# A change to a kernel

A Trainium2 kernel in raw Bass. Each change is traced through the code before it is run; then its result is given, and at the end why.

## The inputs

From the reference program:

~~~python
kernel_name = 'mk_gnn_resnorm_d4_gnn_r8_561e7b'
~~~

The reference program's inputs, by name, type and shape:

~~~text
x: float32 [12500, 16]
src: int32 [412500]
dst: int32 [412500]
edge_attr_16: float32 [412500, 16]
edge_type_8: int32 [412500]
L0_gnn_edge_emb: float32 [8, 256]
L0_gnn_w_ih: float32 [48, 16]
L0_gnn_w_hh: float32 [48, 16]
L0_gnn_b_ih: float32 [48]
L0_gnn_b_hh: float32 [48]
L1_gnn_We: float32 [16, 256]
L1_gnn_be: float32 [256]
L1_gnn_bias: float32 [16]
L2_gnn_W1: float32 [8, 16, 16]
L2_gnn_root1: float32 [16, 16]
L2_gnn_b1: float32 [16]
L2_gnn_W2: float32 [8, 16, 16]
L2_gnn_root2: float32 [16, 16]
L2_gnn_b2: float32 [16]
L3_gnn_W1: float32 [64, 32]
L3_gnn_b1: float32 [64]
L3_gnn_W2: float32 [16, 64]
L3_gnn_b2: float32 [16]
~~~

## The kernel

This version passes the check below. Parts that the changes do not touch are left out, as marked.

~~~python
from contextlib import ExitStack, contextmanager
import concourse.bass as bass
import concourse.mybir as mybir
import numpy as np
F32, I32, BF16 = mybir.dt.float32, mybir.dt.int32, mybir.dt.bfloat16
F16, F8 = mybir.dt.float16, mybir.dt.float8e4
ALU = mybir.AluOpType
ACT = mybir.ActivationFunctionType
AX = mybir.AxisListType
P = 128
N_NODES = 12500
N_EDGES = 412500
D = 16
TYPES = 8
BLOCKS = -(-N_NODES // P)
# ... lines 16 to 19 left out
LOAD_GROUPS = -(-REAL_TILES // P)
# ... lines 21 to 24 left out
Q = 4
QUADS = -(-BLOCKS // Q)
C = 5
# ... lines 28 to 34 left out
NT = GROUPS + 1
BATCH = 10
BATCHES = NT // BATCH
# ... lines 38 to 42 left out
ST_SEL = HOTS * P
ST_KIND = ST_SEL + NT * P
ST_CODE = ST_KIND + NT * 8
# ... lines 46 to 52 stand in the diff
XW = D + ONES
AW = D + 1
X3W = 20
HID = 64
EPS = 1e-5
EVEN = "the count is even, and the loop goes by twos"
# ... lines 59 to 63 left out
    sb = lambda name, shape, dt=F32: ctx.enter_context(nc.sbuf_tensor(name, shape, dt))
    m.src_lo = sb("src_lo", [P, TILES], BF16)
    m.src_hi = sb("src_hi", [P, TILES], BF16)
    m.x = sb("x", [P, BLOCKS, XW])
    m.own48 = sb("own48", [P, BLOCKS + 2, 3, D], BF16)
    m.deg = sb("deg", [P, BLOCKS])
# ... lines 70 to 76 left out
    m.iota = sb("iota", [P, P])
    m.iota_b = sb("iota_b", [P, P], BF16)
# ... lines 79 to 84 left out
    m.zeros = sb("zeros", [P, 384])
    m.steps = sb("steps", [1, BLOCKS + 3], I32)
    m.last = sb("last", [1, BLOCKS], I32)
# ... lines 88 to 107 left out
    sb = lambda name, shape, dt=F32: ctx.enter_context(nc.sbuf_tensor(name, shape, dt))
# ... lines 109 to 123 left out
            def _(sp):
                for s in used:
                    sp.sem_clear(s)
def load_and_constants(nc, m, e, a, tables, rec, spills):
    with ExitStack() as ctx:
        sb = lambda name, shape, dt=F32: ctx.enter_context(nc.sbuf_tensor(name, shape, dt))
        pb = lambda name, shape: ctx.enter_context(nc.psum_tensor(name, shape, F32))
# ... lines 131 to 162 left out
        rows_ready, cols_in_psum, cols_taken, w0_in_psum, ends_ready, ends_in_psum, span_ready, span_in_psum = (
            sem(n) for n in ("rows_ready", "cols_in_psum", "cols_taken", "w0_in_psum", "ends_ready", "ends_in_psum",
                             "span_ready", "span_in_psum"))
        dve_step = sem("dve_step0")
        n_w = [0]
        with nc.Block() as block:
            @block.sync
            def _(sp):
                ids = (a["src"], a["dst"], a["edge_type_8"])
                full = (LOAD_GROUPS - 1) * P * P
# ... lines 173 to 239 left out
            def _(act):
                act.wait_ge(zeros_made, 5)
                for out, in_ in small_loads():
                    act.dma_start(out, in_).then_inc(w_in, 16)
                def group(j):
                    act.wait_ge(cols_in_psum, j + 1)
                    field = lambda n: e.fields[:, bass.ds(j * P, P), n:n + 1].squeeze(2)
                    nc.scalar.copy(src_i[:, bass.ds(j * P, P)], ps_t[0][:, :])
                    nc.scalar.copy(field(3), ps_t[0][:, :])
                    nc.scalar.copy(field(1), ps_t[1][:, :])
                    nc.scalar.activation(field(2), ps_t[2][:, :], ACT.Copy, bias=1.0).then_inc(cols_taken, 1)
                with act.Fori(0, LOAD_GROUPS) as j:
                    group(j)
                act.wait_ge(w_in, 16 * n_w[0])
# ... lines 254 to 411 left out
def sort_pass(nc, m, e, attr, rec, stream, tail):
    with ExitStack() as ctx:
        sb = lambda n, shape, dt=F32: ctx.enter_context(nc.sbuf_tensor(f"sort_{n}", shape, dt))
        pb = lambda n, shape: ctx.enter_context(nc.psum_tensor(f"sort_{n}", shape, F32))
# ... lines 416 to 425 left out
        before = sb("before", [P, Q, C, NT])
# ... lines 427 to 437 left out
        made = sb("made", [P, 2, ST_BYTES // 2], BF16)
        spill_f = sb("spill_f", [1, Q])
# ... lines 440 to 445 stand in the diff
        ps_total = ps_count[:, :, :, HALF * C * NT:HALF * C * NT + HALF * NT].rearrange("p a w (q g) -> p a w q g", q=HALF)
        ps_late_all = pb("ps_late", [P, 512])
# ... lines 448 to 461 stand in the diff
        READY = 4 + 2 * C + Q
        ROW_GROUPS = NT // 4
# ... lines 464 to 484 left out
        with nc.Block() as block:
# ... lines 486 to 575 left out
            def _(act):
# ... lines 577 to 583 left out
                def prepare(n):
# ... lines 585 to 590 left out
                    with act.Fori(i0, i1) as i:
                        for q in range(Q):
                            now = tiles(t0[q] + local(i, i0) * C, C)
# ... lines 594 to 629 left out
            def _(pe):
                mm = nc.tensor.matmul
                def count(a):
                    now = bass.ds(a & 1, 1)
                    pe.wait_ge(hot_made, a + 1)
                    pe.wait_ge(taken, a + 1)
                    for w in range(2):
# ... lines 637 to 639 left out
                        for c in range(C):
                            for later in range(c + 1, C):
                                mm(ps_before[:, now, w, :, later, :].squeeze(1), m.ones_b[:, :], one(c), start=False, stop=True,
                                   skip_group_check=True)
                            last = mm(ps_total[:, now, w, :, :].squeeze(1), m.ones_b[:, :], one(c), start=False, stop=c == C - 1,
                                      skip_group_check=True)
# ... lines 646 to 660 left out
                def turn(b, h):
                    pe.wait_ge(codes_made, b + 1)
                    for n in range(GROUPS_ALL):
                        pe.wait_ge(rows_taken, b * GROUPS_ALL + n + 1)
                        if n == 2 * ROW_GROUPS:
                            pe.wait_ge(sel_t_made, b + 1)
                        if n >= 2 * ROW_GROUPS:
                            pe.sem_inc(pe_passed, 1)
                        for k in range(4):
                            j = 4 * (n % ROW_GROUPS) + k
                            if n < 2 * ROW_GROUPS:
                                what = 1 - n // ROW_GROUPS
                                last = mm(ps_rows[:, n & 1, k, :], code[:, h, what, j:j + 1].to_broadcast([P, P]),
                                          m.ident_h[:, :], start=True, stop=True)
                            else:
# ... lines 676 to 688 stand in the diff
                v.memset(hot_all[:, :, :, :], 0.0)
                v.memset(late_wide[:, :], 0.0)
                v.memset(ring[:, :, :, :, :], 1.0).then_inc(ring_made, 1)
# ... lines 692 to 704 left out
                dve.sem_inc(taken, 2)
                dve.sem_inc(rows_taken, 2)
                dve.sem_inc(built, 2)
                def find(i, n):
                    a = i + n
                    now = bass.ds(a & 1, 1)
                    dve.wait_ge(counted, a + 1)
                    dve.wait_ge(keys_ready, a + 1)
                    shape = [P, 2, HALF * C, NT]
                    v.tensor_tensor(hot_all[:, now, :, 0:HALF * C * NT].squeeze(1).rearrange("p w (k g) -> p w k g", g=NT),
                                    keys[:, place_of(i), :, :].squeeze(1).rearrange("p (w q) c -> p w (q c)", w=2)
                                    .unsqueeze(3).to_broadcast(shape),
                                    row[:, :].unsqueeze(1).unsqueeze(1).to_broadcast(shape), ALU.is_equal).then_inc(hot_made, 1)
                def place(i, n):
                    a = i + n
                    now = bass.ds(a & 1, 1)
# ... lines 721 to 736 left out
                    v.tensor_tensor(base[:, :, :].rearrange("p (w q) g -> p w q g", w=2),
                                    base[:, :, :].rearrange("p (w q) g -> p w q g", w=2),
                                    ps_total[:, now, :, :, :].squeeze(1), ALU.add).then_inc(taken, 1)
# ... lines 740 to 768 left out
                    dve.sem_inc(dve_passed, 1)
# ... lines 770 to 773 left out
                def one_quad(n):
# ... lines 775 to 777 left out
                    v.tensor_scalar(row[:, :], m.iota[:, 0:NT], row_first[:, bass.ds(n, 1)], None, ALU.add)\
                        .then_inc(base_made, 1)
                    dve.wait_ge(base_made, n + 1)
                    find(i0, n)
                    with dve.Fori(i0, i1) as i:
# ... lines 783 to 794 stand in the diff
                    v.tensor_tensor(now[:, ST_KIND:ST_CODE].rearrange("p (j t) -> p j t", t=TYPES),
                                    m.iota[:, 1:1 + TYPES].unsqueeze(1).to_broadcast([P, NT, TYPES]),
                                    recb[:, h, :, D + 3:D + 4].to_broadcast([P, NT, TYPES]), ALU.is_equal, saturate=False)
                    dve.wait_ge(rows_taken, b * GROUPS_ALL + ROW_GROUPS + 2)
                    dve.sem_inc(dve_passed, 1)
                    sel_t = now[:, ST_SELT:ST_SELT + NT * P].rearrange("p (j n) -> p j n", n=P)
                    for js in (slice(0, NT - 1), slice(NT - 1, NT)):
                        last = v.tensor_scalar(sel_t[:, js, :], rows_dst[:, js, 0:P], m.node[:, 0:1], None, ALU.is_equal,
                                               saturate=False)
                    last.then_inc(sel_t_made, 1)
                    hot3 = now[:, 0:GROUPS * SPREAD * P].rearrange("p (j k n) -> p j k n", k=SPREAD, n=P)
                    for w in range(3):
                        js = slice(w * THIRD, (w + 1) * THIRD)
                        dve.wait_ge(rows_taken, b * GROUPS_ALL + ROW_GROUPS + ((w + 1) * THIRD + 3) // 4 + 2)
                        dve.sem_inc(dve_passed, 1)
                        for k in range(SPREAD):
                            v.tensor_scalar(hot3[:, js, k, :], rows_code[:, js, :], m.code_of[:, k:k + 1], None, ALU.is_equal,
                                            saturate=False)
                    v.tensor_scalar(now[:, (HOTS - 1) * P:HOTS * P], rows_code[:, SELF, :], m.code_of[:, 0:1], None,
                                    ALU.is_equal, saturate=False).then_inc(codes_used, 1)
                    dve.wait_ge(sel_t_made, b + 1)
                    dve.wait_ge(codes_used, b + 1)
                    dve.sem_inc(built, 1)
                one_quad(0)
                with dve.Fori(0, QUADS - 1) as n:
                    one_quad(n + 1)
                    for q in range(Q):
                        build(n * Q + q, q & 1)
                i0, i1 = all_steps(dve)
                with dve.Fori(i0, i1) as i:
# ... lines 825 to 841 left out
                v.tensor_tensor(spill_sum[1][:, 1:Q], spill_sum[0][:, 1:Q], spill_sum[0][:, 0:Q - 1], ALU.add).then_inc(base_made, 1)
                dve.wait_ge(base_made, QUADS + 5)
                v.tensor_copy(spill_sum[0][:, 0:2], spill_sum[1][:, 0:2])
# ... lines 845 to 850 stand in the diff
        sb = lambda n, shape, dt=F32: ctx.enter_context(nc.sbuf_tensor(f"{name}_{n}", shape, dt))
        pb = lambda n, shape: ctx.enter_context(nc.psum_tensor(f"{name}_{n}", shape, F32))
# ... lines 853 to 856 left out
        outer = sb("outer", [P, cols])
# ... lines 858 to 865 left out
        src_ready, turned, same_made, outer_made, sums_ready, place_made, out_ready, step, passed = (
            sem(n) for n in ("src_ready", "turned", "same_made", "outer_made", "sums_ready", "place_made", "out_ready",
                             "step", "passed"))
        rec_in, landed, added = (m.dma_sem(f"{name}_{n}") for n in ("rec_in", "landed", "added"))
# ... lines 870 to 873 left out
        with nc.Block() as block:
            @block.sync
            def _(sp):
                n = count(sp)
                for q in range(Q):
                    with sp.Fori(n[q], n[q + 1]) as i:
                        sp.wait_ge(out_ready, i + 1)
                        sp.sem_inc(passed, 1)
                        at = nc.s_assert_within((i - n[q]) * P + SLOTS, 0, TRASH, skip_runtime_bounds_check_because=BOUNDED)
                        sp.dma_start(recs[:, :], rec[q][bass.ds(at, P), :]).then_inc(rec_in, 16)
            @block.gpsimd
            def _(pool):
                n = total(pool)
                with pool.Fori(0, n) as i:
                    pool.wait_ge(src_ready, i + 1)
                    pool.sem_inc(passed, 1)
                    nc.gpsimd.indirect_dma_start(
                        out=xg[:, :], out_offset=None, in_=table,
                        in_offset=bass.IndirectOffsetOnAxis(ap=src[:, 0:1], axis=0)).then_inc(landed, 16)
                    pool.wait_ge(out_ready, i + 2)
                    pool.wait_ge(added, i * 16)
                    pool.sem_inc(passed, 1)
                    nc.gpsimd.indirect_dma_start(
                        out=sums, out_offset=bass.IndirectOffsetOnAxis(ap=out_idx[:, 0:1], axis=0),
                        in_=out_rows[:, :], in_offset=None, compute_op=ALU.add).then_inc(added, 16)
                pool.wait_ge(added, n * 16)
            @block.tensor
            def _(pe):
                n = total(pe)
                with pe.Fori(0, n) as i:
                    pe.wait_ge(rec_in, i * 16 + 16)
                    nc.tensor.transpose(rows_d[:, :], recs[:, D + 2:D + 3].to_broadcast([P, P]), m.ident[:, :])\
                        .then_inc(turned, 1)
                    pe.wait_ge(same_made, i + 1)
                    pe.wait_ge(outer_made, i + 1)
                    nc.tensor.matmul(summed[:, :], same[:, :], outer[:, :], start=True, stop=True).then_inc(sums_ready, 1)
            @block.scalar
            def _(act):
                n = total(act)
                with act.Fori(0, n) as i:
                    act.wait_ge(sums_ready, i + 1)
                    act.wait_ge(added, i * 16)
                    act.wait_ge(place_made, i + 1)
                    nc.scalar.copy(out_idx[:, :], place[:, :])
                    nc.scalar.copy(out_rows[:, :], summed[:, :]).then_inc(out_ready, 1)
            @block.vector
            def _(dve):
# ... lines 921 to 924 left out
                with dve.Fori(0, n) as i:
                    dve.wait_ge(rec_in, i * 16 + 16)
                    v.tensor_copy(src[:, :], recs[:, D + 4:D + 5]).then_inc(src_ready, 1)
                    if not by_attr:
                        v.tensor_scalar(outer[:, cols - TYPES:cols], m.iota[:, 1:1 + TYPES], recs[:, D + 3:D + 4], None,
                                        ALU.is_equal).then_inc(step, 1)
# ... lines 931 to 944 left out
                    kinds = recs[:, 0:AW] if by_attr else outer[:, cols - TYPES:cols]
                    v.tensor_tensor(outer[:, 0:wide * D].rearrange("p (w f) -> p w f", f=D),
                                    kinds.unsqueeze(2).to_broadcast([P, wide, D]),
                                    xg[:, :].unsqueeze(1).to_broadcast([P, wide, D]), ALU.mult).then_inc(outer_made, 1)
def kind_pass(nc, m, name, stream, spilled, layer, by_count=None, count=False, weights=(), width=D):
# ... lines 950 to 957 stand in the diff
        sem = ctx.enter_context(stage_semaphores(nc, name))
        chunks_in = [BATCH * SPREAD] * (BATCHES - 1) + [HOTS - (BATCHES - 1) * BATCH * SPREAD]
        hot = [sb(f"hot{q}", [P, chunks_in[q] * P // 2], BF16) for q in range(BATCHES)]
        sel = [sb(f"sel{q}", [P, BATCH * P // 2], BF16) for q in range(BATCHES)]
        kind = [sb(f"kind{q}", [P, BATCH * TYPES // 2], BF16) for q in range(BATCHES)]
        extra = [sb(f"extra{h}", [P, sums_w + TYPES]) for h in range(2)]
        feats = [sb(f"feats{n}", [P, BATCH, 3, D], BF16) for n in range(2)]
        masks = [sb(f"masks{n}", [P, BATCH, TYPES, D], BF16) for n in range(2)]
        full = [sb(f"full{n}", [P, BATCH, cols_all], BF16) for n in range(2)]
# ... lines 967 to 988 stand in the diff
        with nc.Block() as block:
            @block.sync
            def _(sp):
                def load_hot(b, q):
                    at, n = q * BATCH * SPREAD * P // 2, chunks_in[q] * P // 2
                    sp.dma_start(hot[q][:, :], stream[bass.ds(b, 1), :, at:at + n].squeeze(0)).then_inc(hot_in[q], 16)
                def load_sel(b, q):
                    at, n = (ST_SEL + q * BATCH * P) // 2, BATCH * P // 2
# ... lines 997 to 1002 left out
                def next_block(b, b2, h):
                    for q in range(BATCHES):
                        sp.wait_ge(gathered, b * BATCHES + q + 1)
                        sp.sem_inc(passed, 1)
                        load_hot(b2, q)
                        sp.wait_ge(expanded, b * BATCHES + q + 3)
                        sp.sem_inc(passed, 1)
                        load_kind(b2, q)
                        sp.wait_ge(added, b * BATCHES + q + 3)
                        sp.sem_inc(passed, 1)
                        load_sel(b2, q)
                        if q == 0 and h is not None:
                            sp.wait_ge(finished, b + 2)
                            sp.sem_inc(passed, 1)
# ... lines 1017 to 1022 left out
                with nc.Fori(0, BLOCKS - 2, 2, engines=[sp.engine], hint_back_edge=True) as pair:
                    b = nc.s_assert_within(pair, 0, BLOCKS - 4, skip_runtime_bounds_check_because=EVEN)
# ... lines 1025 to 1027 left out
                last = BLOCKS - 1
                for q in range(2):
                    sp.wait_ge(gathered, last * BATCHES + q + 1)
# ... lines 1031 to 1052 stand in the diff
                def gather(b, q, h):
                    now = hots(hot[q])
                    pe.wait_ge(taken, b * BATCHES + q + 1)
                    if q == BATCHES - 1:
                        pe.wait_ge(rows_ready, b + 1)
                    pe.wait_ge(hot_in[q], b * 16 + 16)
                    pe.sem_inc(pe_passed, 1)
                    for n in range(BATCH):
                        j = q * BATCH + n
# ... lines 1062 to 1067 left out
                    last.then_inc(gathered, 1)
                def scatter(b, q, h):
                    now = hots(sel[q])
                    pe.wait_ge(expanded, b * BATCHES + q + 3)
                    pe.wait_ge(sel_in[q], b * 16 + 16)
                    if q == 0:
                        pe.wait_ge(finished, b + 1)
                    pe.sem_inc(pe_passed, 1)
                    for n in range(BATCH):
                        j = q * BATCH + n
                        last = mm(acc[h][:, 0:cols_all], now[:, n * P:(n + 1) * P],
                                  full[q & 1][:, n, :], start=j == 0, stop=j == NT - 1)
                    last.then_inc(added, 1)
                def turn(b):
                    pe.wait_ge(own_made, b + 1)
                    for n, (c, w) in enumerate(chunks):
                        last = nc.tensor.transpose(acc_t[0:w, n, :], own[:, c:c + w], m.ident[:, :])
                    last.then_inc(own_turned, 1)
                def multiply(b):
                    pe.wait_ge(turned_out, b + 1)
# ... lines 1088 to 1103 stand in the diff
                    b = nc.s_assert_within(pair, 0, BLOCKS - 2, skip_runtime_bounds_check_because=EVEN)
                    for h in range(2):
                        gather(b + h, 2, h)
                        scatter(b + h, 0, h)
                        turn(b + h)
                        gather(b + h, 3, h)
                        scatter(b + h, 1, h)
# ... lines 1111 to 1123 stand in the diff
                    kinds = hots(kind[q]).rearrange("p (j t) -> p j t", t=TYPES)
                    act.wait_ge(expanded, b * BATCHES + q + 1)
                    act.wait_ge(kind_in[q], b * 16 + 16)
                    act.sem_inc(act_passed, 1)
                    nc.scalar.copy(masks[q & 1][:, :, :, :], kinds.unsqueeze(3).to_broadcast([P, BATCH, TYPES, D]))
                    act.wait_ge(gathered, b * BATCHES + q + 1)
                    nc.scalar.copy(feats[q & 1][:, :, :, :].rearrange("p j k f -> p (j k f)"), got[q & 1][:, 0:BATCH * 3 * D])\
                        .then_inc(taken, 1)
                def turned(b):
                    act.wait_ge(own_turned, b + 1)
                    for n, (c, w) in enumerate(chunks):
                        last = nc.scalar.copy(own_t[0:w, n, :], acc_t[0:w, n, :])
                    last.then_inc(turned_out, 1)
                def keep(b):
                    act.wait_ge(multiplied, b + 1)
                    nc.scalar.copy(m.r_all[:, bass.ds(b, 1), 0:width].squeeze(1), res[:, :])
                nc.scalar.copy(own_rows[:, 0, :, :], m.own48[:, 0, :, :]).then_inc(rows_ready, 1)
                act.sem_inc(expanded, 2)
                take(0, 0, 0)
                with nc.Fori(0, BLOCKS, 2, engines=[act.engine], hint_back_edge=True) as pair:
                    b = nc.s_assert_within(pair, 0, BLOCKS - 2, skip_runtime_bounds_check_because=EVEN)
                    for h in range(2):
                        take(b + h, 1, h)
                        nc.scalar.copy(own_rows[:, 1 - h, :, :], m.own48[:, bass.ds(b + (h + 1), 1), :, :].squeeze(1))\
                            .then_inc(rows_ready, 1)
# ... lines 1149 to 1154 left out
                keep(BLOCKS)
            @block.vector
            def _(dve):
# ... lines 1158 to 1174 stand in the diff
                    by_kind = sums.rearrange("p (t f) -> p t f", f=D)
                    dve.wait_ge(own_turned, b + 1)
                    v.tensor_copy(own[:, sums_w:sums_w + XW], m.x[:, at, :].squeeze(1))
                    dve.wait_ge(added, b * BATCHES + BATCHES + 2)
                    v.tensor_reduce(by_kind, acc[h][:, 0:cols].rearrange("p (t k f) -> p t f k", k=3, f=D), AX.X, ALU.add)\
# ... lines 1180 to 1186 left out
                    if by_count is not None:
                        v.tensor_tensor(by_kind, by_kind, by_count[:, at, :].squeeze(1).unsqueeze(2).to_broadcast([P, TYPES, D]),
                                        ALU.mult).then_inc(own_made, 1)
                    else:
                        dve.sem_inc(own_made, 1)
                    dve.sem_inc(finished, 1)
                dve.sem_inc(finished, 2)
                v.memset(own[:, :], 0.0).then_inc(own_made, 1)
                dve.wait_ge(own_made, 1)
                expand(0, 0, 0)
                with nc.Fori(0, BLOCKS, 2, engines=[dve.engine], hint_back_edge=True) as pair:
                    b = nc.s_assert_within(pair, 0, BLOCKS - 2, skip_runtime_bounds_check_because=EVEN)
                    for h in range(2):
                        for q in range(1, BATCHES):
# ... lines 1201 to 1212 stand in the diff
        sem = ctx.enter_context(stage_semaphores(nc, name))
        st = [sb(f"st{h}", [P, ST_SEL // 2], BF16) for h in range(2)]
        recb = [sb(f"recb{h}", [P, NT, RW]) for h in range(2)]
        extra = [sb(f"extra{h}", [P, cols]) for h in range(2)]
        dst_lo = [sb(f"dst_lo{h}", [P, NT]) for h in range(2)]
        feats = [sb(f"feats{n}", [P, BATCH, D]) for n in range(2)]
        sel = [sb(f"sel{n}", [P, BATCH, P]) for n in range(2)]
        outer = [sb(f"outer{n}", [P, BATCH, cols]) for n in range(2)]
# ... lines 1221 to 1225 left out
        src_hi, src_lo = sb("src_hi", [P, 2, share]), sb("src_lo", [P, 2, share])
# ... lines 1227 to 1230 left out
        hist = pb("hist", [P, 512])[:, 0:BLOCKS]
        st_in = [m.dma_sem(f"{name}_st_in{h}") for h in range(2)]
        extra_in = [m.dma_sem(f"{name}_extra_in{h}") for h in range(2)]
        (gathered, taken, expanded, added, finished, own_made, own_turned, turned_out, multiplied, lo_made, passed,
         rows_ready, pe_passed, hist_made, hist_summed, src_taken, pool_passed, away_made) = (
            sem(n) for n in ("gathered", "taken", "expanded", "added", "finished", "own_made", "own_turned", "turned_out",
# ... lines 1237 to 1241 left out
        with nc.Block() as block:
            @block.sync
            def _(sp):
# ... lines 1245 to 1254 left out
                with nc.Fori(0, QUADS - 1, engines=[sp.engine], hint_back_edge=True) as n:
                    b = n * Q
                    for k in range(Q):
                        sp.wait_ge(added, (b + k) * BATCHES + BATCHES + 2)
# ... lines 1259 to 1266 left out
            def _(pool):
                g = nc.gpsimd
                with nc.Fori(0, BLOCKS, 2, engines=[pool.engine], hint_back_edge=True) as pair:
                    b = nc.s_assert_within(pair, 0, BLOCKS - 2, skip_runtime_bounds_check_because=EVEN)
                    for h in range(2):
                        now = bass.ds((b + h) * share + first_tile, share)
                        pool.wait_ge(hist_made, b + h + 1)
                        g.tensor_copy(src_hi[:, h, :], m.src_hi[:, now]).then_inc(src_taken, 1)
                        g.tensor_copy(src_lo[:, h, :], m.src_lo[:, now]).then_inc(src_taken, 1)
            @block.tensor
            def _(pe):
                mm = nc.tensor.matmul
                def histogram(b, h):
                    pe.wait_ge(hist_made, b + 3)
                    for n in range(share):
                        last = mm(hist[:, :], ends1[h][:, n, BLOCKS:], ends1[h][:, n, 0:BLOCKS], start=False, stop=False,
                                  skip_group_check=True)
                    last.then_inc(hist_summed, 1)
                def gather(b, q, h):
                    now = hots(h)
# ... lines 1287 to 1340 left out
                mm(hist[:, :], m.zeros[:, 0:P], m.zeros[:, 0:BLOCKS], start=False, stop=True,
                   skip_group_check=True).then_inc(multiplied, 1)
# ... lines 1343 to 1374 left out
            def _(dve):
# ... lines 1376 to 1379 left out
                def expand(b, q, h):
                    js = slice(q * BATCH, (q + 1) * BATCH)
                    shape = [P, BATCH, AW, D]
# ... lines 1383 to 1422 left out
        step = sem("step")
        with nc.Block() as block:
            @block.vector
            def _(dve):
                v = nc.vector
                x = m.x[:, :, 0:D]
                if first:
                    v.memset(m.x3[:, :, :], 0.0)
                    v.memset(m.own48[:, BLOCKS:BLOCKS + 2, :, :], 0.0)
                v.tensor_copy(m.own48[:, 0:BLOCKS, 0, :], x).then_inc(step, 1)
                dve.wait_ge(step, 1)
                v.tensor_tensor(rest[:, :, :], x, m.own48[:, 0:BLOCKS, 0, :], ALU.subtract).then_inc(step, 1)
                v.tensor_tensor(m.own48[:, 0:BLOCKS, 1, :], x, m.own48[:, 0:BLOCKS, 0, :], ALU.subtract).then_inc(step, 1)
                dve.wait_ge(step, 3)
                v.tensor_tensor(m.own48[:, 0:BLOCKS, 2, :], rest[:, :, :], m.own48[:, 0:BLOCKS, 1, :], ALU.subtract).then_inc(step, 1)
                dve.wait_ge(step, 4)
def node_pass(nc, m, name, body, table_out=None):
    with ExitStack() as ctx:
        sb = lambda n, shape, dt=F32: ctx.enter_context(nc.sbuf_tensor(f"{name}_{n}", shape, dt))
# ... lines 1442 to 1444 left out
        step, to_act, from_act, x_ready = (sem(n) for n in ("step", "to_act", "from_act", "x_ready"))
# ... lines 1446 to 1474 left out
            def _(act):
                for n, (func, out, in_) in enumerate(asked):
                    act.wait_ge(to_act, n + 1)
                    nc.scalar.activation(out, in_, func).then_inc(from_act, 1)
            @block.sync
            def _(sp):
                if table_out is not None:
                    sp.wait_ge(x_ready, 1)
                    sp.dma_start(table_out.rearrange("(b p) f -> p b f", p=P), m.x[:, :, 0:D]).then_inc(x_out, 16)
                    sp.wait_ge(x_out, 16)
# ... lines 1485 to 1488 left out
        def _(dve):
            nc.vector.tensor_copy(m.x3[:, :, 0:D], m.x[:, :, 0:D])
            nc.vector.tensor_scalar(keep[:, :, :], m.r[:, :, 0:D], 0.0, None, ALU.max).then_inc(h_ready, 1)
            dve.wait_ge(h_ready, 1)
            nc.vector.tensor_copy(m.x[:, :, 0:D], keep[:, :, :]).then_inc(h_ready, 1)
        @block.sync
        def _(sp):
            sp.wait_ge(h_ready, 2)
            sp.dma_start(table_out.rearrange("(b p) f -> p b f", p=P), m.x[:, :, 0:D]).then_inc(h_out, 16)
            sp.wait_ge(h_out, 16)
# ... lines 1499 to 1501 left out
        step, to_act, from_act = (sem(n) for n in ("step", "to_act", "from_act"))
# ... lines 1503 to 1506 left out
            def _(dve):
                v = nc.vector
                v.tensor_reduce(t[:, :], m.cnt[:, :, :], AX.X, ALU.add).then_inc(step, 1)
                dve.wait_ge(step, 1)
                v.tensor_tensor(t[:, :], t[:, :], m.deg[:, :], ALU.add).then_inc(step, 1)
                dve.wait_ge(step, 2)
                v.tensor_scalar(t[:, :], t[:, :], 1e-5, None, ALU.max).then_inc(to_act, 1)
                dve.wait_ge(from_act, 1)
                v.reciprocal(m.deg[:, :], m.deg[:, :]).then_inc(step, 1)
                dve.wait_ge(step, 3)
                v.tensor_copy(m.x3[:, :, D:D + 1].squeeze(2), m.deg[:, :])
                v.tensor_copy(m.x3[:, :, 0:D], m.x[:, :, 0:D]).then_inc(step, 1)
            @block.scalar
            def _(act):
                act.wait_ge(to_act, 1)
                nc.scalar.activation(m.deg[:, :], t[:, :], ACT.Sqrt).then_inc(from_act, 1)
            @block.sync
            def _(sp):
                sp.wait_ge(step, 4)
                sp.dma_start(table3.rearrange("(b p) f -> p b f", p=P), m.x3[:, :, :]).then_inc(out_done, 16)
                sp.wait_ge(out_done, 16)
def spill_sheaf_pass(nc, m, rec, table, sums):
    with ExitStack() as ctx:
        sb = lambda n, shape, dt=F32: ctx.enter_context(nc.sbuf_tensor(f"x4_{n}", shape, dt))
        pb = lambda n, shape: ctx.enter_context(nc.psum_tensor(f"x4_{n}", shape, F32))
# ... lines 1532 to 1559 left out
        ones_made, ids_ready, idx_ready, turned, x_ready, hid_in_psum, hid_ready, v_ready, same_made, msg_made, sums_ready, \
            place_made, out_ready, step, passed = (
                sem(n) for n in ("ones_made", "ids_ready", "idx_ready", "turned", "x_ready", "hid_in_psum", "hid_ready", "v_ready",
                                 "same_made", "msg_made", "sums_ready", "place_made", "out_ready", "step", "passed"))
        rec_in, landed, added = (m.dma_sem(f"x4_{n}") for n in ("rec_in", "landed", "added"))
# ... lines 1565 to 1567 left out
        with nc.Block() as block:
            @block.sync
            def _(sp):
                n = [0] + [sp.value_load(m.spill[0:1, k:k + 1], min_val=1, max_val=TILES * Q) for k in range(1, Q + 1)]
                for k in range(Q):
                    with nc.Fori(n[k], n[k + 1], engines=[sp.engine], hint_back_edge=True) as i:
                        sp.wait_ge(out_ready, i + 1)
                        sp.sem_inc(passed, 1)
                        at = nc.s_assert_within((i - n[k]) * P + SLOTS, 0, TRASH, skip_runtime_bounds_check_because=BOUNDED)
                        sp.dma_start(recs[:, :], rec[k][bass.ds(at, P), :]).then_inc(rec_in, 16)
            @block.gpsimd
            def _(pool):
                n = total(pool)
                with nc.Fori(0, n, engines=[pool.engine], hint_back_edge=True) as i:
                    pool.wait_ge(idx_ready, i + 1)
                    pool.sem_inc(passed, 1)
                    for k in range(2):
                        nc.gpsimd.indirect_dma_start(
                            out=xg[:, k, :], out_offset=None, in_=table,
                            in_offset=bass.IndirectOffsetOnAxis(ap=idx[:, k:k + 1], axis=0)).then_inc(landed, 16)
                    pool.wait_ge(out_ready, i + 2)
                    pool.wait_ge(added, i * 32)
                    pool.sem_inc(passed, 1)
                    for k in range(2):
                        nc.gpsimd.indirect_dma_start(
                            out=sums[k], out_offset=bass.IndirectOffsetOnAxis(ap=out_idx[:, k:k + 1], axis=0),
                            in_=out_rows[:, k, :], in_offset=None, compute_op=ALU.add).then_inc(added, 16)
                pool.wait_ge(added, n * 32)
            @block.tensor
            def _(pe):
                mm, tr = nc.tensor.matmul, nc.tensor.transpose
# ... lines 1599 to 1618 left out
            def _(act):
                n = total(act)
                act.wait_ge(ones_made, 1)
                with nc.Fori(0, n, engines=[act.engine], hint_back_edge=True) as i:
                    act.wait_ge(turned, i + 1)
                    nc.scalar.copy(x_t[0:D, :, :], ps_x[0:D, 0:2, :]).then_inc(x_ready, 1)
                    act.wait_ge(hid_in_psum, i + 1)
                    nc.scalar.activation(hid[:, :], ps_h, ACT.Relu).then_inc(hid_ready, 1)
                    act.wait_ge(sums_ready, i + 1)
                    act.wait_ge(added, i * 32)
                    act.wait_ge(place_made, i + 1)
                    nc.scalar.copy(out_idx[:, :], place[:, :])
                    nc.scalar.copy(out_rows[:, :, :], summed).then_inc(out_ready, 1)
# ... lines 1632 to 1682 left out
def slot_sheaf_pass(nc, m, stream, tail):
# ... lines 1684 to 1687 left out
    NS = NT // SUB
    SET = (0, 1, 2, 0, 1)
    with ExitStack() as ctx:
        sb = lambda n, shape, dt=F32: ctx.enter_context(nc.sbuf_tensor(f"sheaf_{n}", shape, dt))
        pb = lambda n, shape: ctx.enter_context(nc.psum_tensor(f"sheaf_{n}", shape, F32))
# ... lines 1693 to 1748 left out
        with nc.Block() as block:
# ... lines 1750 to 1863 left out
            def _(pe):
                mm = nc.tensor.matmul
                def turn(s_all, s):
                    q, first = s >> 1, (s & 1) * SUB
                    now, own_side = hots(gather[q]), side[s // (NS // 2)]
# ... lines 1869 to 2093 left out
            def _(sp):
                for k in range(2):
                    sp.dma_start(part[k][:, :, :], sums[k][0:NODE_PAD, :].rearrange("(b p) f -> p b f", p=P))\
                        .then_inc(part_in, 16)
                sp.wait_ge(part_in, 32)
# ... lines 2099 to 2110 left out
            def _(sp):
                whole = (BLOCKS - 1) * P
                sp.dma_start(out[0:whole, :].rearrange("(b p) f -> p b f", p=P), m.x[:, 0:BLOCKS - 1, 0:D])\
                    .then_inc(y_done, 16)
                sp.dma_start(out[whole:N_NODES, :], m.x[0:LAST_NODES, BLOCKS - 1, 0:D]).then_inc(y_done, 16)
                sp.wait_ge(y_done, 32)
# ... lines 2117 to 2119 left out
        feats = m.x[:, :, 0:D]
# ... lines 2121 to 2134 left out
        y, feats = tmp[0][:, :, :], m.x[:, :, 0:D]
# ... lines 2136 to 2210 left out
~~~

## The check

Each version is built for the chip and then run in the instruction-level simulator with its race detector on. The run must end, and the outputs must be finite and agree with the reference within bounds. A version can fail by a data race, a semaphore race, a deadlock, NaN or inf, wrong values, a read of memory that it has not written, or a refusal by the build. The simulator fills memory that was never written with NaN and refuses most reads of bytes that still belong to an earlier tile.

## Change 1, to the kernel above

~~~diff
--- before.py
+++ after.py
@@ -46,7 +46,8 @@
 ST_SELT = ST_CODE + NT * 4
 ST_BYTES = ST_SELT + NT * P
 NOWHERE = 1000000.0
-SHARES = (5, 18, 5, 5)
+ATTR_SHARE = 18
+SORT_SHARE = 15
 LOCAL = 4095
 T_BIG = 4096.0
 ONES = 2
@@ -440,6 +441,12 @@
         spill_i = sb("spill_i", [1, Q], I32)
         spill_sum = [sb(f"spill_sum{k}", [1, Q]) for k in range(2)]
         zero_rec = sb("zero_rec", [P, RW])
+        ends_room = m.own48.rearrange("p b k f -> p (b k f)").bitcast(F8)
+        sources = sb("sources", [P, 2, 2, SORT_SHARE], BF16)
+        lo1 = [ends_room[:, h * SORT_SHARE * P:(h + 1) * SORT_SHARE * P].rearrange("p (t n) -> p t n", n=P) for h in range(2)]
+        hi_at = 2 * SORT_SHARE * P
+        hi1 = [ends_room[:, hi_at + h * SORT_SHARE * BLOCKS:hi_at + (h + 1) * SORT_SHARE * BLOCKS]
+               .rearrange("p (t n) -> p t n", n=BLOCKS) for h in range(2)]
         HALF = Q // 2
         ps_count = pb("ps_count", [P, 2, 2, 512])
         ps_before = ps_count[:, :, :, 0:HALF * C * NT].rearrange("p a w (q c g) -> p a w q c g", q=HALF, c=C)
@@ -448,14 +455,16 @@
         ps_late = ps_late_all[:, 0:Q * C].rearrange("p (q c) -> p q c", q=Q)
         ps_late_total = ps_late_all[:, Q * C:Q * C + Q]
         ps_rows = pb("ps_rows", [P, 2, 4, P])
+        ps_hist = pb("ps_hist", [P, 512])
+        hist = ps_hist[:, 0:BLOCKS]
         (keys_ready, fields_ready, idx_ready, scattered, hot_made, counted, taken, late_made, late_counted, step,
          rows_ready, rows_taken, codes_made, built, passed, sp_passed, base_made, ring_made, spill_made,
-         dve_passed, pe_passed, act_passed, sel_t_made, codes_used) = (
+         dve_passed, pe_passed, act_passed, sel_t_made, codes_used, sources_taken, ends_made, ends_summed, hist_done) = (
             sem(n) for n in (
                 "keys_ready", "fields_ready", "idx_ready", "scattered", "hot_made", "counted", "taken", "late_made",
                 "late_counted", "step", "rows_ready", "rows_taken", "codes_made", "built", "passed", "sp_passed",
                 "base_made", "ring_made", "spill_made", "dve_passed", "pe_passed",
-                "act_passed", "sel_t_made", "codes_used"))
+                "act_passed", "sel_t_made", "codes_used", "sources_taken", "ends_made", "ends_summed", "hist_done"))
         landed = [m.dma_sem(f"sort_landed{k}") for k in range(2)]
         attr_in, rec_in, stored, wiped = (m.dma_sem(f"sort_{n}") for n in ("attr_in", "rec_in", "stored", "wiped"))
         LINKS = 14
@@ -676,13 +685,25 @@
                                 last = mm(ps_rows[:, n & 1, k, :], hots(h)[:, ST_SELT + j * P:ST_SELT + (j + 1) * P],
                                           m.ident_b[:, :], start=True, stop=True)
                         last.then_inc(rows_ready, 1)
+                def count_sources(b, h):
+                    pe.wait_ge(ends_made, b + 1)
+                    pe.sem_inc(pe_passed, 1)
+                    for n in range(SORT_SHARE):
+                        last = mm(hist, lo1[h][:, n, :], hi1[h][:, n, :], start=False, stop=False, skip_group_check=True)
+                    last.then_inc(ends_summed, 1)
+                mm(hist, m.zeros[:, 0:P], m.zeros[:, 0:BLOCKS], start=True, stop=False, skip_group_check=True)
+                pe.sem_inc(ends_summed, 2)
                 one_quad(0)
                 with pe.Fori(0, QUADS - 1) as n:
                     one_quad(n + 1)
                     for q in range(Q):
                         turn(n * Q + q, q & 1)
+                        count_sources(n * Q + q, q & 1)
                 for b in range((QUADS - 1) * Q, BLOCKS):
                     turn(b, b & 1)
+                    count_sources(b, b & 1)
+                mm(hist, m.zeros[:, 0:P], m.zeros[:, 0:BLOCKS], start=False, stop=True, skip_group_check=True)\
+                    .then_inc(hist_done, 1)
             @block.vector
             def _(dve):
                 v = nc.vector
@@ -783,12 +804,25 @@
                         find(i + 1, n)
                         place(i, n)
                     dve.sem_inc(taken, 1)
+                def split_sources(b, h):
+                    dve.wait_ge(sources_taken, b + 1)
+                    dve.wait_ge(ends_summed, b + 1)
+                    dve.sem_inc(dve_passed, 1)
+                    for k, (out, w) in enumerate(((hi1, BLOCKS), (lo1, P))):
+                        shape = [P, SORT_SHARE, w]
+                        last = v.tensor_tensor(out[h], sources[:, h, k, :].unsqueeze(2).to_broadcast(shape),
+                                               m.iota[:, 0:w].unsqueeze(1).to_broadcast(shape), ALU.is_equal, saturate=False)
+                    last.then_inc(ends_made, 1)
                 def build(b, h):
                     now = hots(h)
+                    mine = bass.ds(b * SORT_SHARE + ATTR_SHARE * BLOCKS, SORT_SHARE)
+                    v.tensor_copy(sources[:, h, 0, :], m.src_hi[:, mine])
+                    v.tensor_copy(sources[:, h, 1, :], m.src_lo[:, mine]).then_inc(sources_taken, 1)
                     dve.wait_ge(rec_in, b * 16 + 16)
                     v.tensor_copy(code[:, h, 0, :], recb[:, h, :, D + 1:D + 2].squeeze(2))
                     v.tensor_scalar(code[:, h, 1, :], recb[:, h, :, D + 2:D + 3].squeeze(2), m.minus_first[:, bass.ds(b, 1)],
                                     None, ALU.add).then_inc(codes_made, 1)
+                    split_sources(b, h)
                     dve.wait_ge(stored, b * 32 + 32)
                     dve.sem_inc(dve_passed, 1)
                     v.tensor_copy(made[:, h, ST_CODE // 2:ST_SELT // 2].bitcast(F32), recb[:, h, :, D + 1:D + 2].squeeze(2))
@@ -845,6 +879,8 @@
                 v.tensor_tensor(spill_sum[0][:, 2:Q], spill_sum[1][:, 2:Q], spill_sum[1][:, 0:Q - 2], ALU.add).then_inc(base_made, 1)
                 dve.wait_ge(base_made, QUADS + 6)
                 v.tensor_copy(m.spill[:, 1:Q + 1], spill_sum[0][:, :])
+                dve.wait_ge(hist_done, 1)
+                v.tensor_tensor(m.deg[:, :], m.deg[:, :], hist, ALU.add)
 def spill_pass(nc, m, name, rec, table, sums, wide, by_attr):
     cols = wide * D + (0 if by_attr else TYPES)
     with ExitStack() as ctx:
@@ -950,8 +986,6 @@
     cols = TYPES * 3 * D
     cols_all = cols + (TYPES if count else 0)
     sums_w = TYPES * D
-    share = SHARES[layer]
-    first_tile = sum(SHARES[:layer]) * BLOCKS
     with ExitStack() as ctx:
         sb = lambda n, shape, dt=F32: ctx.enter_context(nc.sbuf_tensor(f"{name}_{n}", shape, dt))
         pb = lambda n, shape: ctx.enter_context(nc.psum_tensor(f"{name}_{n}", shape, F32))
@@ -967,22 +1001,18 @@
         own = sb("own", [P, sums_w + XW])
         own_t = sb("own_t", [P, 2, P])
         own_rows = sb("own_rows", [P, 2, 3, D], BF16)
-        hi1 = [sb(f"hi1{h}", [P, share, BLOCKS], BF16) for h in range(2)]
-        lo1 = [sb(f"lo1{h}", [P, share, P], BF16) for h in range(2)]
-        src_hi, src_lo = sb("src_hi", [P, 2, share]), sb("src_lo", [P, 2, share])
         acc = [pb(f"acc{h}", [P, 512]) for h in range(2)]
         got = [pb(f"got{n}", [P, 512]) for n in range(2)]
         acc_t = pb("acc_t", [P, 4, P])
         res = pb("res", [P, 512])[:, 0:width]
-        hist = pb("hist", [P, 512])[:, 0:BLOCKS]
         hot_in = [m.dma_sem(f"{name}_hot_in{q}") for q in range(BATCHES)]
         sel_in = [m.dma_sem(f"{name}_sel_in{q}") for q in range(BATCHES)]
         kind_in = [m.dma_sem(f"{name}_kind_in{q}") for q in range(BATCHES)]
         extra_in = [m.dma_sem(f"{name}_extra_in{h}") for h in range(2)]
-        (gathered, taken, expanded, added, finished, own_made, own_turned, turned_out, multiplied, hist_made, hist_summed,
-         step, passed, src_taken, rows_ready, pe_passed, dve_passed, act_passed) = (
+        (gathered, taken, expanded, added, finished, own_made, own_turned, turned_out, multiplied,
+         step, passed, rows_ready, pe_passed, dve_passed, act_passed) = (
             sem(n) for n in ("gathered", "taken", "expanded", "added", "finished", "own_made", "own_turned", "turned_out",
-                             "multiplied", "hist_made", "hist_summed", "step", "passed", "src_taken", "rows_ready", "pe_passed", "dve_passed", "act_passed"))
+                             "multiplied", "step", "passed", "rows_ready", "pe_passed", "dve_passed", "act_passed"))
         chunks = ((0, sums_w), (sums_w, XW))
         def hots(tile):
             return tile[:, :].bitcast(F8)
@@ -1031,22 +1061,6 @@
                     load_hot(0, q)
                 sp.wait_ge(expanded, last * BATCHES + 3)
                 load_kind(0, 0)
-            @block.gpsimd
-            def _(pool):
-                g = nc.gpsimd
-                with nc.Fori(0, BLOCKS, 2, engines=[pool.engine], hint_back_edge=True) as pair:
-                    b = nc.s_assert_within(pair, 0, BLOCKS - 2, skip_runtime_bounds_check_because=EVEN)
-                    for h in range(2):
-                        now = bass.ds((b + h) * share + first_tile, share)
-                        pool.wait_ge(hist_summed, b + h + 1)
-                        g.tensor_copy(src_hi[:, h, :], m.src_hi[:, now]).then_inc(src_taken, 1)
-                        g.tensor_copy(src_lo[:, h, :], m.src_lo[:, now]).then_inc(src_taken, 1)
-                        pool.wait_ge(src_taken, (b + h) * 2 + 2)
-                        pool.sem_inc(passed, 1)
-                        for n in range(share):
-                            g.tensor_scalar(hi1[h][:, n, :], m.iota_b[:, 0:BLOCKS], src_hi[:, h, n:n + 1], None, ALU.is_equal)
-                            last = g.tensor_scalar(lo1[h][:, n, :], m.iota_b[:, :], src_lo[:, h, n:n + 1], None, ALU.is_equal)
-                        last.then_inc(hist_made, 1)
             @block.tensor
             def _(pe):
                 mm = nc.tensor.matmul
@@ -1088,16 +1102,8 @@
                     for n, (c, w) in enumerate(chunks):
                         last = mm(res[:, :], own_t[0:w, n, :], weights[n], start=n == 0, stop=n == len(chunks) - 1)
                     last.then_inc(multiplied, 1)
-                def histogram(b, h):
-                    pe.wait_ge(hist_made, b + 1)
-                    for n in range(share):
-                        last = mm(hist[:, :], lo1[h][:, n, :], hi1[h][:, n, :], start=False, stop=False,
-                                  skip_group_check=True)
-                    last.then_inc(hist_summed, 1)
-                pe.sem_inc(hist_summed, 2)
                 pe.sem_inc(added, 2)
                 pe.sem_inc(taken, 2)
-                mm(hist[:, :], m.zeros[:, 0:P], m.zeros[:, 0:BLOCKS], start=True, stop=False, skip_group_check=True)
                 gather(0, 0, 0)
                 gather(0, 1, 0)
                 with nc.Fori(0, BLOCKS, 2, engines=[pe.engine], hint_back_edge=True) as pair:
@@ -1111,13 +1117,10 @@
                         gather(b + h + 1, 0, 1 - h)
                         multiply(b + h)
                         scatter(b + h, 2, h)
-                        histogram(b + h, h)
                         gather(b + h + 1, 1, 1 - h)
                         scatter(b + h, 3, h)
                 turn(BLOCKS)
                 multiply(BLOCKS)
-                mm(hist[:, :], m.zeros[:, 0:P], m.zeros[:, 0:BLOCKS], start=False, stop=True,
-                   skip_group_check=True).then_inc(multiplied, 1)
             @block.scalar
             def _(act):
                 def take(b, q, h):
@@ -1158,17 +1161,15 @@
                 v = nc.vector
                 def expand(b, q, h):
                     kinds = hots(kind[q]).rearrange("p (j t) -> p j t", t=TYPES)
-                    shape = [P, BATCH, TYPES, D]
+                    shape = [P, BATCH, TYPES, 3, D]
                     dve.wait_ge(taken, b * BATCHES + q + 3)
                     dve.wait_ge(added, b * BATCHES + q + 1)
                     dve.sem_inc(dve_passed, 1)
                     if count:
                         v.tensor_copy(full[q & 1][:, :, cols:cols_all], kinds)
-                    for k in range(3):
-                        last = v.tensor_tensor(full[q & 1][:, :, 0:cols].rearrange("p j (t k f) -> p j t k f", t=TYPES, k=3)[:, :, :, k, :],
-                                               feats[q & 1][:, :, k:k + 1, :].to_broadcast(shape),
-                                               masks[q & 1][:, :, :, :], ALU.mult)
-                    last.then_inc(expanded, 1)
+                    v.tensor_tensor(full[q & 1][:, :, 0:cols].rearrange("p j (t k f) -> p j t k f", t=TYPES, k=3),
+                                    feats[q & 1][:, :, :, :].unsqueeze(2).to_broadcast(shape),
+                                    masks[q & 1][:, :, :, :].unsqueeze(3).to_broadcast(shape), ALU.mult).then_inc(expanded, 1)
                 def finish(b, h, b2):
                     at = bass.ds(b, 1)
                     sums = own[:, 0:sums_w]
@@ -1201,12 +1202,10 @@
                             expand(b + h, q, h)
                         expand(b + h + 1, 0, 1 - h)
                         finish(b + h, h, b)
-                dve.wait_ge(multiplied, BLOCKS + 2)
-                v.tensor_tensor(m.deg[:, :], m.deg[:, :], hist[:, :], ALU.add)
 def attr_pass(nc, m, name, stream, rec, spilled, weights):
     cols = AW * D
-    share = SHARES[1]
-    first_tile = SHARES[0] * BLOCKS
+    share = ATTR_SHARE
+    first_tile = 0
     with ExitStack() as ctx:
         sb = lambda n, shape, dt=F32: ctx.enter_context(nc.sbuf_tensor(f"{name}_{n}", shape, dt))
         pb = lambda n, shape: ctx.enter_context(nc.psum_tensor(f"{name}_{n}", shape, F32))
~~~

### Trace

1. The hunks, in order.
- Constants: `SHARES = (5, 18, 5, 5)` gives way to `ATTR_SHARE = 18`, `SORT_SHARE = 15`.
- `sort_pass` SBUF: `ends_room` is an F8 view of `m.own48`; new `sources`; `lo1`, `hi1` are slices of `ends_room`.
- `sort_pass` PSUM: new `ps_hist` [P, 512]; semaphores `sources_taken`, `ends_made`, `ends_summed`, `hist_done`.
- PE: `count_sources`, opening and closing zero matmuls on `hist`.
- DVE: `split_sources`, two copies into `sources` at the head of `build`.
- DVE end: `m.deg += hist` after `hist_done`.
- `kind_pass`: histogram buffers, gpsimd block, `histogram`, the final add and three semaphores removed.
- `kind_pass.expand`: three `tensor_tensor` over `k` merged into one with shape `[P, BATCH, TYPES, 3, D]`.
- `attr_pass`: `share = 18`, `first_tile = 0`.

2. Tile coverage. BLOCKS = ceil(12500/128) = 98, QUADS = 25. The old shares sum to 33, covering tiles 0 to 3233. Now `attr_pass` covers 0 to 18·98 − 1 = 1763. `mine` starts at b·15 + 1764: b = 0 gives 1764..1778, b = 50 gives 2514..2528, b = 97 gives 3219..3233. The union is again 0..3233, each tile once, so `m.src_hi` is read within its former range.

3. Room in `own48`. A partition holds 100·3·16 bf16 = 9600 bytes, so `ends_room` has 9600 F8 elements. `lo1[0]` is 0..1919, `lo1[1]` 1920..3839, `hi_at` = 3840, `hi1[0]` 3840..5309, `hi1[1]` 5310..6779. All four are disjoint and below 9600. Do the one-hots clobber live features? The printed writer of `own48` is the split stage (`v.tensor_copy(m.own48[:, 0:BLOCKS, 0, :], x)` and the subtractions, which rewrite blocks 0..97, bytes 0..9407). The two zeroed tail blocks begin at byte 9408, beyond 6779. The call order of the stages is left out.

4. PSUM in `sort_pass`. `ps_count` [2, 2, 512] takes 4 banks, `ps_late` 1, `ps_rows` [2, 4, 128] fp32 is 4 KiB, 2 banks, `ps_hist` 1. The printed total is 8 of 8; lines 416 to 425 and 427 to 437 are left out. `hist` has a bank to itself, so the `start=True` matmuls on `ps_rows` do not clear its written-bits. The opening matmul with `start=True` writes all 128 partitions × 98 columns before any accumulation.

5. `sources`, writer and reader. Both copies are on DVE; the second increments `sources_taken`, and `split_sources` waits `sources_taken >= b + 1` before reading. At b = 0 the value is 1, at b = 97 it is 98. The rewrite of half h at build b + 2 follows the reads of `split_sources(b)`: do they finish first? `build(b)` ends by waiting on `codes_used >= b + 1`, raised by a DVE instruction issued after those reads, and the DVE queue is strict FIFO by the Trainium skill, "PSUM — Partial Sum Buffer". That wait closes it.

6. `lo1`/`hi1` between DVE and PE. PE waits `ends_made >= b + 1`, raised by the `lo1` write, the later of the two. DVE overwrites half h at block b after `ends_summed >= b + 1`; with the initial 2, b = 0 and 1 pass at once, b = 2 needs 3, that is `count_sources(0)` complete, the last reader of half 0; b = 97 needs 98, `count_sources(95)`. Can a later increment meet the wait? `count_sources(b - 1)` brings the value to b + 2 only after `count_sources(b - 2)`, as matmuls complete in order, so the count is monotone from one engine.

7. Cycle between PE and DVE. PE order: `turn(b)`, `count_sources(b)`, `turn(b + 1)`. `turn(b)` needs `codes_made >= b + 1` and later `sel_t_made`; DVE raises `codes_made`, then enters `split_sources(b)`, which needs only `count_sources(b - 2)`, already behind PE, and raises `ends_made` before it waits on `rows_taken`. `count_sources(b)` finds `ends_made` raised. At the quad boundary PE finishes `count_sources(4n + 3)` before `one_quad(n + 2)`, and DVE has built that block before its own `one_quad`. No wait depends on a later step. The DVE builds of blocks 96 and 97 are in lines left out; they go through the same `build`.

8. Operands of `split_sources`. Output [P, 15, w] in F8 with `saturate=False`, inputs with two free dimensions, both from partition 0. F8 may start at any byte. The matmul takes F8 `lo1` [128, 128] and F8 `hi1` [128, 98], writing 98 fp32 columns; 0 and 1 are exact in F8, and the bf16 values up to 127 compare exactly with the fp32 iota.

9. The final add. `dve.wait_ge(hist_done, 1)` orders the PSUM read after the closing matmul, one PSUM input only. `m.deg` is now read in `sort_pass`; its first writer is in lines left out. Its consumer, the degree stage, gets the sort share earlier than before, plus the `attr_pass` share.

10. Removed waits in `kind_pass`. The gpsimd waits on `hist_summed` and `src_taken`, the PE wait on `hist_made` and the DVE wait `multiplied >= BLOCKS + 2` go. `multiplied` still rises once per `multiply`, 99 times, and `keep(BLOCKS)` waits for 99. The removed DVE wait guarded only `hist`.

11. The merged `expand`. The output is `p j t k f`, the inputs are broadcast to `[P, 10, 8, 3, 16]`: four free dimensions, where the old form had three (`[P, BATCH, TYPES, D]`). Can each operand be encoded? The output collapses: f, k, t are contiguous, at most two dimensions remain. `feats` has steps j 48, t 0, k 16, f 1; k and f merge into 48, leaving three. `masks` has steps j 128, t 16, k 0, f 1; j and t merge into 80 of step 16, leaving three. So each operand alone reduces to three, yet no common split does: `feats` needs j and t apart, `masks` needs k and f apart. The Trainium skill, "DVE: scalar operands, raw-bit mode, write accounting and state across instructions", names the tensor-tensor layout as three 3-D patterns. As written, every operand carries four free dimensions against that 3-D layout, and every printed `tensor_tensor` of the passing version stays at three or fewer (`find`: `[P, 2, HALF * C, NT]`; `attr_pass`: `[P, BATCH, AW, D]`). The instruction fits only if each pattern is collapsed separately; whether the builder does so, the Trainium skill does not say. In value, the product `feats[j, k, f] · masks[j, t, f]` equals the old three, and `expanded` still rises once per call.

12. Weighing. Steps 2 to 10 close on printed lines: coverage is unchanged, the aliased slices fit, the new waits are monotone and acyclic, PSUM totals 8 banks. Step 11 leaves one open place: four free dimensions on a 3-D layout. Each operand does reduce to three with the element order kept, which is all the encoding needs, since every operand has its own pattern and streams the same 3840 elements per partition. On that count the instruction is expressible, and a refusal would rest on builder behaviour not shown. The riskiest new access otherwise is the overwrite of `lo1[h]`/`hi1[h]` under PE's reads, closed by `dve.wait_ge(ends_summed, b + 1)`. The forecast is a pass, with a refusal of the merged `tensor_tensor` as the likeliest alternative.

Verdict before the run: it passes the check (chance of passing: 57 in 100).

### Result

The version passed the check. It also gave the right result on a Trainium2 chip.

## Why change 1 passed

A near version failed with a data race:

~~~text
PsumBankConflict: PSUM bank conflict (core 0): DVE WRITE(sort_ps_hist) and the earlier PE WRITE(sort_ps_hist) both use PSUM bank 7, partitions 0-31, and nothing orders them: the earlier instruction is PE instruction #85 and engine DVE is only synchronized with PE instructions through #84.
Prior Instruction I-3099 :  PE Matmult out=[dt.float32@sort_ps_hist_set:[[512, 128], [1, 98]]] in=[dt.float32@zeros_set:[[384, 128], [1, 98]], dt.float32@zeros_set:[[384, 128], [1, 128]]] start_tensor_calc=True stop_tensor_calc=False tile_size=(128, 128) tile_position=(0, 0) 
[cut]
~~~

From that version to this one:

~~~diff
--- before.py
+++ after.py
@@ -457,13 +457,13 @@
         ps_rows = pb("ps_rows", [P, 2, 4, P])
         ps_hist = pb("ps_hist", [P, 512])
-        hist, numbers = ps_hist[:, 0:BLOCKS], ps_hist[:, P:2 * P]
+        hist = ps_hist[:, 0:BLOCKS]
         (keys_ready, fields_ready, idx_ready, scattered, hot_made, counted, taken, late_made, late_counted, step,
          rows_ready, rows_taken, codes_made, built, passed, sp_passed, base_made, ring_made, spill_made,
-         dve_passed, pe_passed, act_passed, sel_t_made, codes_used, numbers_made, sources_taken, ends_made, ends_summed, hist_done) = (
+         dve_passed, pe_passed, act_passed, sel_t_made, codes_used, sources_taken, ends_made, ends_summed, hist_done) = (
             sem(n) for n in (
                 "keys_ready", "fields_ready", "idx_ready", "scattered", "hot_made", "counted", "taken", "late_made",
                 "late_counted", "step", "rows_ready", "rows_taken", "codes_made", "built", "passed", "sp_passed",
                 "base_made", "ring_made", "spill_made", "dve_passed", "pe_passed",
-                "act_passed", "sel_t_made", "codes_used", "numbers_made", "sources_taken", "ends_made", "ends_summed", "hist_done"))
+                "act_passed", "sel_t_made", "codes_used", "sources_taken", "ends_made", "ends_summed", "hist_done"))
         landed = [m.dma_sem(f"sort_landed{k}") for k in range(2)]
         attr_in, rec_in, stored, wiped = (m.dma_sem(f"sort_{n}") for n in ("attr_in", "rec_in", "stored", "wiped"))
@@ -812,5 +812,5 @@
                         shape = [P, SORT_SHARE, w]
                         last = v.tensor_tensor(out[h], sources[:, h, k, :].unsqueeze(2).to_broadcast(shape),
-                                               numbers[:, 0:w].unsqueeze(1).to_broadcast(shape), ALU.is_equal, saturate=False)
+                                               m.iota[:, 0:w].unsqueeze(1).to_broadcast(shape), ALU.is_equal, saturate=False)
                     last.then_inc(ends_made, 1)
                 def build(b, h):
@@ -850,6 +850,4 @@
                     dve.wait_ge(codes_used, b + 1)
                     dve.sem_inc(built, 1)
-                v.tensor_copy(numbers, m.iota[:, :]).then_inc(numbers_made, 1)
-                dve.wait_ge(numbers_made, 1)
                 one_quad(0)
                 with dve.Fori(0, QUADS - 1) as n:
~~~

The most fragile place is the new bank `ps_hist`, in which PE keeps an accumulation open from the opening matmul `mm(hist, m.zeros[:, 0:P], m.zeros[:, 0:BLOCKS], start=True, stop=False, ...)` to the closing one. It holds because DVE touches that bank once in the printed code, in `m.deg += hist`, after `dve.wait_ge(hist_done, 1)`, and `split_sources` compares against `m.iota[:, 0:w]` in SBUF.

The near version put `numbers = ps_hist[:, P:2 * P]` in the same bank and filled it with `v.tensor_copy(numbers, m.iota[:, :])`. The message names a DVE write to `sort_ps_hist` against I-3099, the opening matmul (`start_tensor_calc=True`, 98 columns), in bank 7; the DVE write is that copy, the only DVE write to `ps_hist` in the printed diffs. Its wait on `numbers_made` ordered DVE only against itself. Columns 128 to 255 are disjoint from 0 to 97, which does not help: the rule, from the Trainium skill, "PSUM — Partial Sum Buffer", is that two engines in one bank and quadrant at once collide even at different addresses. Message and page agree. The reads of `numbers` in `split_sources(b)` would likely also overlap `count_sources(b - 1)` (not run).

The passing version drops the copy and the PSUM operand. The reuse of `lo1[h]` and `hi1[h]` is held by `dve.wait_ge(ends_summed, b + 1)`. The chip run was also right.

The trace in hindsight. The forecast was right. Steps 4 and 9 decided it: `hist` has its own bank, and the DVE read waits on `hist_done`. Step 6 closed the reuse of `lo1` and `hi1`. Step 12's "Steps 2 to 10 close on printed lines" claims too much, since steps 3, 4, 7 and 9 themselves point to lines left out. The result settles step 11's doubt: the merged `tensor_tensor` with four free dimensions built and gave right values, on the chip too; step 12's case that each operand collapses separately was a guess about the builder. Steps 3 (stage order around `own48`), 4 (further PSUM tensors), 7 (builds of blocks 96 and 97) and 9 (first writer of `m.deg`) rested on left-out lines; the pass settles them for this run.

To carry over. When a change adds a PSUM tensor in which PE accumulates over a whole stage, list every VectorE or ScalarE access to that bank, spare columns included, and check that a semaphore orders each against every matmul it could overlap: the access waits for the matmuls before it, and PE waits for the access before the matmuls after it.
